# Adaptive-norm block with windowed top-k attention, Hebbian terms and gated experts

A Trainium2 kernel in raw Bass, and a series of changes to it. Each change is traced through the code, then its result is given.

The kernel works on 8 sequences of 1024 tokens in 64 chunks of 128, and each engine runs its own unrolled instruction stream. A prologue normalises x, projects queries for all tokens and computes modulation values, and it begins the routing values from token 0 of each sequence. After it, the engines walk software-pipelined steps from -3 to 67, in which one step handles different chunks at different stages. The tensor engine fills PSUM banks, the activation and vector engines empty them, and the sync queue moves operand rows, inputs and results. Counting semaphores such as pn_ready, nst_ready and d2_ready are the ordering between engines, and most buffers have one, two or four slots indexed by the chunk number.

## The inputs

The reference program's inputs, by name, type and shape:

~~~text
L0_attn_x: float32 [8, 1024, 128]
L0_attn_enc_q: float32 [8, 128, 16]
L0_attn_enc_v: float32 [8, 128, 16]
L0_attn_metric_w1: float32 [128, 64]
L0_attn_metric_b1: float32 [64]
L0_attn_metric_w2: float32 [64, 128]
L0_attn_metric_b2: float32 [128]
L0_attn_base_metric: float32 [8, 16]
L0_attn_hebb_U: float32 [8, 16, 4]
L0_attn_hebb_V: float32 [8, 4, 16]
L0_attn_decoder: float32 [128, 128]
L0_ffn_Wr: float32 [8, 128]
L0_ffn_A: float32 [8, 64, 128]
L0_ffn_Bw: float32 [8, 128, 64]
L0_c: float32 [8, 128]
L0_wmod: float32 [128, 768]
~~~

## The kernel

This version passes the check below. Parts that the changes do not touch are left out, as marked.

~~~python
from contextlib import ExitStack
import struct
import numpy as np
import concourse.bass as bass
from concourse import mybir
ALU = mybir.AluOpType
ACT = mybir.ActivationFunctionType
F32 = mybir.dt.float32
BF16 = mybir.dt.bfloat16
AX_X = mybir.AxisListType.X
P = 128
NB, T, D = 8, 1024, 128
NH, HD = 8, 16
WIN, TOPK = 64, 32
RANK = 4
NE, ER = 8, 64
NR, NG = 4, 2
TP = T + WIN
CH = P
NCH = NB * T // CH
CPB = T // CH
HALF = 512
VD = HD + 1
HW = WIN // 2
QH0 = WIN
QW = 2 * HD
B0 = WIN + QW
PW = B0 + WIN
SW = 3 * B0
NBLK = T // WIN + 1
VP = 2 * VD
NT = 17
BIG = 1e30
GONE = -3e38
KEEP = -16.0
EPS_LN = 1e-5
GATE2 = 0.2 * 0.2
C_ID = 0
C_MASK = C_ID + P
C_OWN = C_MASK + PW + 2
C_ROW = C_OWN + 2 * CH
C_SELN = C_ROW + 3
C_SELQ = C_SELN + NG * NH
C_SELE = C_SELQ + NR * HD
C_BLK = C_SELE + HD
C_EXP = C_BLK + NG * NR
C_END = C_EXP + NE * ER
# ... lines 48 to 90 left out
def adaln_block(nc, x, encq, encv, w1, b1, w2, b2, base, hebu, hebv, dec, wr, amat, bmat, cin, wmod, consts, counts, out):
    ctx = ExitStack()
    def sb(name, shape, dt=F32):
        return ctx.enter_context(nc.sbuf_tensor(name, shape, dt))
    def sem(name):
        return ctx.enter_context(nc.semaphore(name))
    with ctx:
# ... lines 98 to 184 left out
        t1 = sb("t1", [P, NH * HD])
        t2 = sb("t2", [P, NH * HD])
        osp = sb("osp", [P, 2, NH * HD])
        oT = sb("oT", [P, 2, CH])
        xs = sb("xs", [P, 4, D])
        x2 = sb("x2", [P, 2, D])
        st_c = sb("st_c", [P, 6])
        mv_c = sb("mv_c", [P, 2, 2])
        lv_c = sb("lv_c", [P, 1])
        nm_c = sb("nm_c", [P, 2])
        rs_c = sb("rs_c", [P, 2])
        n_c = sb("n_c", [P, 2, D])
        h2T = sb("h2T", [P, 2, CH])
        yo = sb("yo", [P, 2, D])
        psD = ctx.enter_context(nc.psum_tensor("psD", [P, 4, 512], F32))
        psW = ctx.enter_context(nc.psum_tensor("psW", [P, 2, 512], F32))
        psC = ctx.enter_context(nc.psum_tensor("psC", [P, 512], F32))
        psX = ctx.enter_context(nc.psum_tensor("psX", [P, 512], F32))
# ... lines 203 to 310 left out
        oT_ready = sem("oT_ready")
        att_ready = sem("att_ready")
        nm_done = sem("nm_done")
        rs_done = sem("rs_done")
        xs_in = [sem(f"xs_in{i}") for i in range(4)]
        x2_ready = sem("x2_ready")
        stc_ready = sem("stc_ready")
        mvc_ready = sem("mvc_ready")
        lnc_done = sem("lnc_done")
        nc_ready = sem("nc_ready")
        pn2_ready = sem("pn2_ready")
        h2T_ready = sem("h2T_ready")
        y_ready = sem("y_ready")
        yo_ready = sem("yo_ready")
        out_in = [sem("out_in0"), sem("out_in1")]
        def need(eng, s, value):
            if value > 0:
                eng.wait_ge(s, value)
        ROWS_IN = 16 * (NR + NG + NG)
        FIRST, LAST = -3, NCH + 3
        def steps(step, routing=None):
            for i in range(FIRST, LAST + 1):
                if routing and i <= 1:
                    routing(i)
                step(i)
        def there(k):
            return 0 <= k < NCH
        def gates_with(k):
            return k // CPB if k % CPB == 1 else None
        def expert_with(k):
            return k // CPB if k % CPB == 3 else None
        def column(k):
            return k * CH + (k // CPB) * WIN
        def new_blocks(k):
            c = k % CPB
            return [2 * c + n for n in range(3) if n or c == 0]
        block = ctx.enter_context(nc.Block())
        @block.sync
        def _(sync):
            xh = x.rearrange("(n c p) d -> p n c d", c=4, p=P)
            sync.dma_start(c_sb[:], cin).then_inc(c_in, 16)
            sync.dma_start(ident, consts[:, C_ID:C_ID + P]).then_inc(ident_in, 16)
            sync.dma_start(xp[:, 0], xh[:, 0]).then_inc(xp_in[0], 16)
            sync.dma_start(wmod_sb[:], wmod).then_inc(wmod_in, 16)
            sync.dma_start(xp[:, 1], xh[:, 1]).then_inc(xp_in[1], 16)
            sync.dma_start(encq_sb[:], encq).then_inc(wq_in, 16)
            sync.dma_start(con[:, C_MASK:C_END], consts[:, C_MASK:C_END]).then_inc(con_in, 16)
            for n in range(2, 4):
                sync.dma_start(xp[:, n], xh[:, n]).then_inc(xp_in[n], 16)
            for dst, src in ((encv_sb, encv), (w1_sb, w1), (b1_sb, b1), (w2_sb, w2), (b2_sb, b2), (base_sb, base),
                             (hebu_sb, hebu), (hebv_sb, hebv), (dec_sb, dec), (wr_sb, wr), (a_sb, amat), (b_sb, bmat)):
                sync.dma_start(dst[:], src).then_inc(wts_in, 16)
            sync.dma_start(count_f.rearrange("p (m j) -> p m j", m=2), counts).then_inc(count_in, 16)
            sync.dma_start(x0_sb[:], x.rearrange("(b t) d -> b t d", b=NB)[:, 0, :]).then_inc(wts_in, 16)
            for n0 in range(4, 2 * NB, 4):
                for u in range(4):
                    sync.wait_ge(xn_ready, n0 - 3 + u)
                    sync.dma_start(xp[:, u], xh[:, bass.ds(n0 + u, 1)].squeeze(1)).then_inc(xp_in[u], 16)
            xc = x.rearrange("(n p) d -> p n d", p=P)
            oc = out.rearrange("(n p) d -> p n d", p=P)
            def step(i):
                k = i + 3
                if there(k):
                    s, c0 = k % 2, column(k)
                    need(sync, dist_ready, k - 1)
                    for r in range(NR):
                        rows = slice(32 * r, 32 * r + HD + 1)
                        sync.dma_start(tst[rows, s], qT_all[rows, :, c0 + WIN:c0 + WIN + CH]).then_inc(rows_in[s], 16)
                    sync.wait_ge(nst_ready, k + 1)
                    sync.wait_ge(s_ready, k + 1)
                    for g in range(NG):
                        sync.dma_start(sst[HD:P:32, s, g].rearrange("p (n x) -> p n x", n=3)[:, :, 0:WIN],
                                       nst[g:NH:NG, s].rearrange("p (n x) -> p n x", n=3)).then_inc(rows_in[s], 16)
                    for g in range(NG):
                        sync.dma_start(tst[HD + 1:P:32, s, g], nst[g:NH:NG, s, WIN:3 * WIN]).then_inc(rows_in[s], 16)
                k = i + 1
                if there(k):
                    need(sync, att_ready, k - 3)
                    sync.dma_start(xs[:, k % 4], xc[:, k]).then_inc(xs_in[k % 4], 16)
                k = i - 4
                if there(k):
                    sync.wait_ge(yo_ready, k + 1)
                    sync.dma_start(oc[:, k], yo[:, k % 2]).then_inc(out_in[k % 2], 16)
            sync.wait_ge(pads_ready, 2 * NB)
            sync.wait_ge(q_ready, 4 * NB)
            sync.wait_ge(hT_ready, 2 * NB)
            sync.wait_ge(ones_set, 5)
            steps(step)
            for s in range(2):
                sync.wait_ge(out_in[s], 16 * NCH // 2)
# ... lines 401 to 403 left out
            def link(ins):
                links[0] += 1
                ins.then_inc(pool_chain, 1)
                pool.wait_ge(pool_chain, links[0])
# ... lines 408 to 528 left out
        def _(act):
# ... lines 530 to 533 left out
            def logvar(n, u):
                act.wait_ge(mv_ready, 4 * n + 4)
                nc.scalar.activation(rs_p[:, u], mv_p[:, u, :, 1], ACT.Ln, bias=bias[:, 0:1]).then_inc(lnv_p, 1)
            def invstd(n, u):
                act.wait_ge(lnv_p, n + 1)
                nc.scalar.activation(rs_p[:, u], rs_p[:, u], ACT.Exp, scale=-0.5).then_inc(rs_ready, 1)
# ... lines 540 to 546 left out
            def modulation(j):
                act.wait_ge(pmod_ready, 2 + j)
                nc.scalar.activation(modn[:, j * 384:(j + 1) * 384], psC[0:NB, 0:384], ACT.Copy).then_inc(modn_ready, 1)
            def hebbian():
                act.wait_ge(pheb_ready, 2)
                for g in range(NG):
                    nc.scalar.activation(selheb[:, g, 1], psX[:, 256 + g * 64:320 + g * 64], ACT.Copy).then_inc(selheb_ready, 1)
                for s in range(2):
                    windows = sst[:, s].rearrange("p g (n x) -> p g n x", n=3)[:, :, 0:2, QH0:B0]
                    heb = psX[:, 384:384 + NG * HD].rearrange("p (g e) -> p g e", g=NG)
                    nc.scalar.activation(windows[:, :, :, HD:QW], heb.unsqueeze(2).broadcast_to([P, NG, 2, HD]),
                                         ACT.Copy).then_inc(selheb_ready, 1)
            def columns(n):
                return bass.ds((n // 2) * TP + WIN + (n % 2) * HALF, HALF)
            def to_hT(n, u):
                b = n // 2
                act.wait_ge(pT_ready, n + 1)
                nc.scalar.activation(hT_all[:, columns(n)], psW[:, u % 2], ACT.Identity, bias=modT[:, 0, bass.ds(b, 1)],
                                     scale=modT[:, 1, bass.ds(b, 1)]).then_inc(hT_ready, 1)
            def to_q(n, u):
                for g in range(NG):
                    act.wait_ge(pq_ready, 2 * n + g + 1)
                    nc.scalar.activation(qT_all[:, g, columns(n)], psD[:, 2 * (u % 2) + g], ACT.Relu,
                                         bias=con[:, C_ROW + 2:C_ROW + 3],
                                         accum_out=qsum[:, g, u % 2, bass.ds(n // 2, 1)]).then_inc(q_ready, 1)
# ... lines 572 to 592 left out
            act.wait_ge(pm1_ready, 1)
            nc.scalar.activation(h1[:], psX[0:64, 0:NB], ACT.Gelu, bias=b1_sb[:]).then_inc(h1_ready, 1)
            act.wait_ge(p0_ready, 1)
            nc.scalar.activation(z8[:, 0:2].rearrange("p a b -> p (a b)"), psW[0:NB, 1, 0:256], ACT.Copy).then_inc(r0_act, 1)
            nc.scalar.activation(z8[:, 2], psW[0:NB, 1, 256:384], ACT.Relu).then_inc(r0_act, 1)
            act.preload_act_table_set("natural_log_exp_and_others")
            act.wait_ge(z_ready, 1)
            nc.scalar.activation(sp[:, 1], sp[:, 0], ACT.Abs).then_inc(sp_act, 1)
            act.wait_ge(sp_act, 1)
            nc.scalar.activation(sp[:, 2], sp[:, 1], ACT.Exp, scale=-1.0).then_inc(sp_act, 1)
            act.wait_ge(r0_dve, 1)
            nc.scalar.activation(s8[:, 2], s8[:, 1], ACT.Ln).then_inc(r0_act, 1)
            act.wait_ge(r0_act, 3)
            nc.scalar.activation(s8[:, 3], s8[:, 2], ACT.Exp, scale=-0.5).then_inc(r0_act, 1)
            act.wait_ge(sp_dve, 1)
            nc.scalar.activation(sp[:, 4], sp[:, 3], ACT.Ln).then_inc(sp_act, 1)
            def routing(i):
                if i == -2:
                    act.wait_ge(r0_dve, 4)
                    nc.scalar.activation(s8[:, 7, 0:1], s8[:, 6, 1:2], ACT.Ln, bias=bias[0:NB, 0:1]).then_inc(r0_act, 1)
                    act.wait_ge(r0_act, 5)
                    nc.scalar.activation(s8[:, 7, 1:2], s8[:, 7, 0:1], ACT.Exp, scale=-0.5).then_inc(r0_act, 1)
                    act.wait_ge(r0_dve, 7)
                    nc.scalar.activation(s8[:, 11], s8[:, 8], ACT.Exp, bias=s8[:, 10, 0:1]).then_inc(r0_act, 1)
            def logarithm(k):
                act.wait_ge(xT_ready, k + 1)
                need(act, w_ready, k - 1)
                if k == 0:
                    act.wait_ge(r0_pe, 3)
                nc.scalar.activation(infl[:, k % 2], pXT, ACT.Ln, bias=bias[:, 1:2]).then_inc(ln_done, 1)
            def root(k):
                e = infl[:, k % 2]
                act.wait_ge(ln_done, k + 1)
                nc.scalar.activation(e, e, ACT.Exp, scale=0.5).then_inc(root_done, 1)
            def influence(k):
                e = infl[:, k % 2]
                act.wait_ge(root_done, k + 1)
                nc.scalar.activation(e, e, ACT.Exp, scale=-1.0).then_inc(infl_ready, 1)
            def step(i):
                k = i - 4
                if there(k):
                    s = k % 2
                    act.wait_ge(mvc_ready, k + 1)
                    need(act, nc_ready, k - 1)
                    need(act, rs_done, k)
                    nc.scalar.activation(lv_c[:], mv_c[:, s, 1:2], ACT.Ln, bias=bias[:, 0:1]).then_inc(lnc_done, 1)
                    nc.scalar.activation(nm_c[:, s:s + 1], mv_c[:, s, 0:1], ACT.Copy, scale=-1.0).then_inc(nm_done, 1)
                    act.wait_ge(lnc_done, k + 1)
                    nc.scalar.activation(rs_c[:, s:s + 1], lv_c[:], ACT.Exp, scale=-0.5).then_inc(rs_done, 1)
                if there(i - 2) and i % 4 == 2:
                    four = (i - 2) // 4
                    act.wait_ge(n2_ready, 4 * four + 4)
                    need(act, rnn_ready, four)
                    nc.scalar.activation(lnn[:], n2[:, four % 2], ACT.Ln, bias=bias[:, 6:7]).then_inc(lnn_done, 1)
                    act.wait_ge(lnn_done, four + 1)
                    need(act, hsc_ready, four)
                    nc.scalar.activation(rnn[:], lnn[:], ACT.Exp, scale=-0.5).then_inc(rnn_ready, 1)
                k = i + 1
                if there(k):
                    act.wait_ge(dist_ready, k + 1)
                    need(act, pair_done, 2 * k)
                    need(act, osp_ready, k - 3)
                    nc.scalar.activation(qh[:, k % 4], pQH, ACT.Copy).then_inc(qhs_ready, 1)
                    need(act, diff_ready, k - 1)
                    need(act, xT_ready, k - 1)
                    nc.scalar.activation(key[:, k % 2].rearrange("p (h j) -> p h j", h=NH), pA, ACT.Relu).then_inc(outer_ready, 1)
                    if k == 1:
                        logarithm(0)
                        root(0)
                        influence(0)
                k = i - 2
                if there(k):
                    act.wait_ge(c_ready, k + 1)
                    need(act, osp_ready, k - 1)
                    pc = pC.rearrange("p (r v x) -> p r v x", r=4, v=2)
                    for v in range(2):
                        rows = slice(v * WIN, (v + 1) * WIN)
                        nc.scalar.activation(cst[rows, k % 2].rearrange("p (r a) e -> p r (a e)", r=4), pc[rows, :, v],
                                             ACT.Copy).then_inc(cst_ready, 1)
                k = i - 1
                if there(k):
                    act.wait_ge(dT_ready, k + 1)
                    need(act, count_ready, k)
                    nc.scalar.activation(fst[:, 0], pDT, ACT.Sign, bias=bias[:, 4:5]).then_inc(f_ready, 1)
                    nc.scalar.activation(fst[:, 1], pDT, ACT.Sign, bias=bias[:, 5:6]).then_inc(f_ready, 1)
                need(act, pnn_ready, min(i + 3, NCH))
                need(act, pn_ready, min(i + 4, NCH))
# ... lines 680 to 691 left out
                if there(k):
                    s = k % 2
                    need(act, rows_in[s], ROWS_IN * (k // 2))
                    nc.scalar.activation(nst[:, s], pN, ACT.Copy).then_inc(nst_ready, 1)
                k = i + 2
                if there(k):
                    need(act, gat_ready, k // 4 - 1)
                    need(act, rnn_ready, k // 4 - 1)
                    nc.scalar.activation(n2[:, k // 4 % 2, k % 4 * NH:(k % 4 + 1) * NH], pNN, ACT.Copy,
                                         scale=-2.0).then_inc(n2_ready, 1)
                k = i - 4
                if there(k):
                    b = k // CPB
                    act.wait_ge(pn2_ready, k + 1)
                    act.wait_ge(att_ready, min(k + 2, NCH))
                    need(act, y_ready, k - 1)
                    nc.scalar.activation(h2T[:, k % 2], pN2, ACT.Identity, bias=modT[:, 3, b:b + 1],
                                         scale=modT[:, 4, b:b + 1]).then_inc(h2T_ready, 1)
                k = i - 3
                if there(k):
                    act.wait_ge(att_ready, k + 1)
                    need(act, y_ready, k - 1)
                    nc.scalar.activation(x2[:, k % 2], pAtt, ACT.Copy).then_inc(x2_ready, 1)
                k = i + 1
                if there(k):
                    act.wait_ge(d2_ready, k + 1)
                    if k:
                        act.wait_ge(dist_ready, min(k + 2, NCH))
                    need(act, pair_done, 2 * k)
                    high = key[:, k % 2].rearrange("p (h u j) -> p h u j", h=NH, u=2)[:, :, 1]
                    nc.scalar.activation(pHi, high, ACT.Copy, scale=-1.0).then_inc(hi_ready, 1)
                    if k:
                        logarithm(k)
                if there(i):
                    act.wait_ge(picked, 6 * i + 6)
                    need(act, w_ready, i)
                    if i == 0:
                        act.wait_ge(top_set, 2)
                    nc.scalar.activation(pHigh, top[:, 1].rearrange("p h n -> p (h n)"), ACT.Copy,
                                         scale=-1.0).then_inc(high_done, 1)
                k = i + 1
                if there(k) and k:
                    root(k)
                k = i - 4
                if there(k):
                    act.wait_ge(y_ready, k + 1)
                    need(act, po_ready, min(k + 3, NCH))
                    need(act, out_in[k % 2], 16 * (k // 2))
                    nc.scalar.activation(yo[:, k % 2], pY, ACT.Copy).then_inc(yo_ready, 1)
                k = i - 2
                if there(k):
                    act.wait_ge(po_ready, k + 1)
                    need(act, att_ready, k - 1)
                    nc.scalar.activation(oT[:, k % 2], pO, ACT.Copy).then_inc(oT_ready, 1)
                k = i + 1
                if there(k) and k:
# ... lines 748 to 750 left out
        def _(dve):
            links = [0]
            def link(ins):
                links[0] += 1
                ins.then_inc(dve_chain, 1)
                dve.wait_ge(dve_chain, links[0])
            v = nc.vector
            def stats(n, u):
                dve.wait_ge(xp_in[u], 16 * (n // 4) + 16)
                for c in range(4):
                    v.bn_stats(st_p[:, u, c], xp[:, u, c]).then_inc(st_ready, 1)
                for c in range(4):
                    dve.wait_ge(st_ready, 4 * n + c + 1)
                    v.bn_aggr(mv_p[:, u, c], st_p[:, u, c]).then_inc(mv_ready, 1)
            def normalise(n, u):
                dve.wait_ge(rs_ready, n + 1)
                need(dve, pT_ready, n - 1)
                for c in range(4):
                    last = v.tensor_scalar(xn[:, u % 2, c], xp[:, u, c], mv_p[:, u, c, 0:1],
                                           rs_p[:, u, c:c + 1], ALU.subtract, ALU.mult)
                last.then_inc(xn_ready, 1)
            def every_8th(b):
                dve.wait_ge(q_ready, 4 * b + 4)
                v.tensor_reduce(qsum8[:, :, bass.ds(b, 1)], qT_all[:, :, bass.ds(b * TP + WIN, T // 8, step=8)],
                                AX_X, ALU.add).then_inc(qsum8_ready, 1)
# ... lines 776 to 837 left out
            link(v.tensor_reduce(s8[:, 0], z8[:, 3].rearrange(h3, h=NH), AX_X, ALU.add))
            v.tensor_scalar(s8[:, 1], s8[:, 0], 1e-18, None, ALU.max).then_inc(r0_dve, 1)
            link(v.tensor_scalar(s8[:, 4], s8[:, 0], GATE2, 0.1, ALU.is_gt, ALU.mult))
            dve.wait_ge(sp_act, 2)
            v.tensor_scalar(sp[:, 3], sp[:, 2], 1.0, None, ALU.add).then_inc(sp_dve, 1)
            dve.wait_ge(sp_dve, 1)
            link(v.tensor_scalar(sp[:, 5], sp[:, 3], -1.0, None, ALU.add))
# ... lines 845 to 852 left out
            v.tensor_scalar(aS[:].rearrange("p g b -> p (g b)"), sp[:, 7], con[:, C_ROW:C_ROW + 1],
                            con[:, C_ROW + 1:C_ROW + 2], ALU.mult, ALU.add).then_inc(aS_ready, 1)
            dve.wait_ge(r0_act, 4)
            link(v.tensor_tensor(s8[:, 5], s8[:, 4], s8[:, 3], ALU.mult))
            link(v.tensor_tensor(z8[:, 4].rearrange(h3, h=NH), hb0.rearrange(h3, h=NH),
                                 s8[:, 5].unsqueeze(2).broadcast_to([NB, NH, HD]), ALU.mult))
            total = TOPK * float(np.exp(-np.sqrt(1e-8)))
            link(v.scalar_tensor_tensor(out=z8[:, 5], in0=v0, scalar=total / (total + 1e-8), in1=z8[:, 4],
                                        op0=ALU.mult, op1=ALU.add))
            v.tensor_tensor(z8[:, 6], z8[:, 5], q0, ALU.mult).then_inc(r0_dve, 1)
            dve.wait_ge(r0_pe, 1)
            v.tensor_copy(o0T[:], psX[:, 128:128 + NB]).then_inc(r0_dve, 1)
            dve.wait_ge(r0_pe, 2)
            link(v.tensor_tensor(z8[:, 7], psX[0:NB, 256:384], gn[:, 0], ALU.mult))
            link(v.tensor_tensor(z8[:, 7], z8[:, 7], x0_sb[:], ALU.add))
            link(v.bn_stats(s8[:, 9, 0:6], z8[:, 7]))
            v.bn_aggr(s8[:, 6, 0:2], s8[:, 9, 0:6]).then_inc(r0_dve, 1)
            dve.wait_ge(r0_act, 6)
            v.tensor_scalar(z8[:, 8], z8[:, 7], s8[:, 6, 0:1], s8[:, 7, 1:2], ALU.subtract, ALU.mult).then_inc(r0_dve, 1)
            dve.wait_ge(r0_pe, 3)
            link(v.tensor_tensor(h0T[:], psX[:, 136:136 + NB], modT[:, 4], ALU.mult))
            v.tensor_tensor(h0T[:], h0T[:], modT[:, 3], ALU.add).then_inc(r0_dve, 1)
            def routing(i):
                if i == -1:
                    dve.wait_ge(r0_pe, 4)
                    lg = s8[:, 8]
                    link(v.tensor_copy(lg, psX[0:NB, 144:144 + NE]))
                    link(v.max(s8[:, 9], lg))
                    v.tensor_scalar(s8[:, 10, 0:1], s8[:, 9, 0:1], -1.0, None, ALU.mult).then_inc(r0_dve, 1)
                    link(v.tensor_scalar(s8[:, 12], lg, s8[:, 9, 1:2], None, ALU.is_gt))
                    link(v.tensor_scalar(s8[:, 13], lg, s8[:, 9, 1:2], None, ALU.is_equal))
                    link(v.tensor_copy(s8[:, 14], s8[:, 13]))
                    for sh in (1, 2, 4):
                        link(v.tensor_copy(s8[:, 15], s8[:, 14]))
                        link(v.tensor_tensor(s8[:, 14, sh:NE], s8[:, 14, sh:NE], s8[:, 15, 0:NE - sh], ALU.add))
            def expert_gates():
                link(v.tensor_reduce(s8[:, 16, 0:1], s8[:, 12], AX_X, ALU.add))
                link(v.tensor_scalar(s8[:, 16, 1:2], s8[:, 16, 0:1], -1.0, 2.0, ALU.mult, ALU.add))
                link(v.tensor_scalar(s8[:, 17], s8[:, 14], s8[:, 16, 1:2], None, ALU.is_le))
                link(v.tensor_tensor(s8[:, 17], s8[:, 17], s8[:, 13], ALU.mult))
                link(v.tensor_tensor(s8[:, 17], s8[:, 17], s8[:, 12], ALU.add))
                dve.wait_ge(r0_act, 7)
                link(v.tensor_tensor(s8[:, 18], s8[:, 11], s8[:, 17], ALU.mult))
                link(v.tensor_reduce(s8[:, 19, 0:1], s8[:, 18], AX_X, ALU.add))
                link(v.reciprocal(s8[:, 19, 1:2], s8[:, 19, 0:1]))
                v.tensor_scalar(s8[:, 20], s8[:, 18], s8[:, 19, 1:2], None, ALU.mult).then_inc(r0_dve, 1)
            def gates(b):
                halves = "p (g x) -> p g x"
                v.tensor_tensor(dec_b[:, b].rearrange(halves, g=NG), dec_sb[:].rearrange(halves, g=NG), pGate[0],
                                ALU.mult).then_inc(gatew_ready, 1)
                v.tensor_copy(g_b[:, b].rearrange(halves, g=NG), pGate[1]).then_inc(gatew_ready, 1)
            def expert(b):
                g = g_b[:, b].rearrange("p (g x) -> p g x", g=NG)
                dve.wait_ge(gatew_ready, 2 * b + 2)
                v.tensor_tensor(g, g, pGate[2], ALU.mult).then_inc(gb_ready, 1)
            def pick(rnd, u):
                where = slice(8 * rnd + 1, 8 * rnd + 9)
                for h in range(NH):
                    last = v.max(top[:, u, h, where], low_high[:, u, h])
                last.then_inc(picked, 1)
            def drop(u):
                for h in range(NH):
                    last = v.match_replace(low_high[:, u, h], top[:, u, h, 1:9], low_high[:, u, h], GONE)
                last.then_inc(picked, 1)
            def spread_gates():
                dve.wait_ge(r0_pe, 6)
                v.tensor_copy(gate_er[:].rearrange("p k b -> p (k b)"), psX[:, 160:160 + 4 * NB]).then_inc(r0_dve, 1)
            def pairs(k):
                lo = key[:, k % 2].rearrange("p (h u j) -> p h u j", h=NH, u=2)[:, :, 0]
                dve.wait_ge(hi_ready, k + 1)
                need(dve, picked, 6 * k - 1)
                v.scalar_tensor_tensor(out=low_high[:, 0], in0=pHi, scalar=-1.0, in1=lo, op0=ALU.mult,
                                       op1=ALU.min).then_inc(pair_done, 1)
                need(dve, picked, 6 * k)
                v.scalar_tensor_tensor(out=low_high[:, 1], in0=lo, scalar=-1.0, in1=pHi, op0=ALU.mult,
                                       op1=ALU.min).then_inc(pair_done, 1)
            def step(i):
                if there(i):
                    dve.wait_ge(pair_done, 2 * i + 1)
                    need(dve, theta_ready, i)
                    pick(0, 0)
                    dve.wait_ge(pair_done, 2 * i + 2)
                    pick(0, 1)
                    dve.wait_ge(picked, 6 * i + 1)
                    drop(0)
                k = i + 1
                if there(k):
                    dve.wait_ge(outer_ready, k + 1)
                    if gates_with(k) is not None:
                        gates(gates_with(k))
                    if expert_with(k) is not None:
                        expert(expert_with(k))
                    e = key[:, k % 2].rearrange("p (h j) -> p h j", h=NH)
                    v.scalar_tensor_tensor(out=e, in0=pB, scalar=0.0, in1=e, op0=ALU.max, op1=ALU.min).then_inc(d2_ready, 1)
                    if k == 0:
                        expert_gates()
                k = i - 2
                if there(k):
                    dve.wait_ge(cst_ready, 2 * k + 2)
                    v.reciprocal(rden[:, k % 2], cst[:, k % 2, :, HD]).then_inc(rden_ready, 1)
                if i == 0:
                    spread_gates()
# ... lines 955 to 958 left out
                if there(k):
                    dve.wait_ge(count_ready, k + 1)
                    dve.wait_ge(infl_ready, k + 1)
                    need(dve, c_ready, k - 1)
                    v.scalar_tensor_tensor(out=wab[:, k % 2, 0], in0=pZ, scalar=KEEP, in1=infl[:, k % 2], op0=ALU.is_ge,
                                           op1=ALU.mult).then_inc(w_ready, 1)
                if there(i):
                    dve.wait_ge(picked, 6 * i + 3)
                    pick(1, 0)
                k = i - 3
                if there(k):
                    dve.wait_ge(x2_ready, k + 1)
                    need(dve, mvc_ready, k)
                    v.bn_stats(st_c[:], x2[:, k % 2]).then_inc(stc_ready, 1)
                if there(i):
                    dve.wait_ge(picked, 6 * i + 4)
                    pick(1, 1)
                if there(k):
                    dve.wait_ge(stc_ready, k + 1)
                    need(dve, nc_ready, k - 1)
                    v.bn_aggr(mv_c[:, k % 2], st_c[:]).then_inc(mvc_ready, 1)
                if there(i + 1):
                    pairs(i + 1)
                if i == -1:
                    dve.wait_ge(r0_pe, 5)
                    v.tensor_copy(gateT[:], psX[0:NE, 152:152 + NB]).then_inc(r0_dve, 1)
                if there(i):
                    dve.wait_ge(high_done, i + 1)
                    need(dve, diff_ready, i - 1)
                    v.tensor_tensor_scan(meet[:, i % 2].rearrange("p h n -> p (h n)"), pHigh,
                                         top[:, 0].rearrange("p h n -> p (h n)"), BIG, ALU.min, ALU.max).then_inc(theta_ready, 1)
            steps(step, routing)
        @block.tensor
        def _(pe):
            mm = nc.tensor.matmul
            pe.wait_ge(warm_set, 1)
            for n in range(14):
                mm(psC[0:1, :], warm[:, 0:1], warm[:], start=True, stop=True)
            pe.wait_ge(sil_ready, 1)
            pe.wait_ge(wmod_in, 16)
            for j in range(6):
                last = mm(psC[:, j * NB:(j + 1) * NB], wmod_sb[:, j * D:(j + 1) * D], sil[:], start=True, stop=True)
            last.then_inc(pmod_ready, 1)
            pe.wait_ge(ident_in, 16)
            def to_pT(n, u):
                pe.wait_ge(xn_ready, n + 1)
                need(pe, hT_ready, n - 1)
                for c in range(4):
                    last = nc.tensor.transpose(psW[:, u % 2, c * P:(c + 1) * P], xn[:, u % 2, c], ident)
                last.then_inc(pT_ready, 1)
            def to_pq(n, u):
                pe.wait_ge(hT_ready, n + 1)
                for g in range(NG):
                    mm(psD[:, 2 * (u % 2) + g], encq_sb[:, g],
                       hT_all[:, bass.ds((n // 2) * TP + WIN + (n % 2) * HALF, HALF)],
                       start=True, stop=True).then_inc(pq_ready, 1)
            def modulation(j):
                pe.wait_ge(modT_ready, 1)
                need(pe, modn_ready, j)
                mm(psC[0:NB, 0:384], sil[:], wmod_sb[:, j * 384:(j + 1) * 384], start=True, stop=True).then_inc(pmod_ready, 1)
            def hebbian():
                pe.wait_ge(diag_ready, 2 * NG)
                for g in range(NG):
                    mm(psX[:, 384 + g * HD:384 + (g + 1) * HD], udiag[:, g].rearrange("k r e -> k (r e)"), hebv_sb[:],
                       start=True, stop=True)
                    mm(psX[:, 256 + g * 64:320 + g * 64], udiag[:, g].rearrange("k r e -> k (r e)"),
                       vdiag[:, g].rearrange("k r e -> k (r e)"), start=True, stop=True).then_inc(pheb_ready, 1)
            to_pT(0, 0)
            to_pT(1, 1)
            pe.wait_ge(wq_in, 16)
            to_pq(0, 0)
            for n0 in range(1, 2 * NB - 4, 4):
                for u in range(4):
                    to_pT(n0 + u + 1, u)
                    to_pq(n0 + u, u + 1)
                    if n0 == 5 and u < 2:
                        modulation(u)
                    if n0 == 5 and u == 2:
                        hebbian()
            for n in range(2 * NB - 3, 2 * NB):
                if n + 1 < 2 * NB:
                    to_pT(n + 1, n + 1)
                to_pq(n, n)
            def keep_clock(bank, width, times):
                for _ in range(times):
                    mm(bank[0:1, 0:NG * width].rearrange("p (g x) -> p g x", g=NG), ident_bf[:, 0:1],
                       mask_bf[:, 0:width].unsqueeze(1).broadcast_to([P, NG, width]), start=True, stop=True)
            pe.wait_ge(bf_set, 3)
            pe.wait_ge(modT_ready, 1)
            keep_clock(psC, PW, 14)
            pe.wait_ge(wts_in, 16 * 13)
# ... lines 1050 to 1056 left out
            for g in range(NG):
                o = psW[0:NB, 1, 0:256].rearrange("p (a r g e) -> p a r g e", a=2, r=NR, g=NG)[:, :, :, g]
                mm(o, qT_all[:, g, first], selheb[:, g].rearrange("p a (r e) -> p a r e", r=NR), start=True, stop=True)
            mm(psW[0:NB, 1, 256:384], hT_all[:, first], encv_sb[:], start=True, stop=True).then_inc(p0_ready, 1)
            pe.wait_ge(h1_ready, 1)
            for g in range(NG):
# ... lines 1063 to 1067 left out
            def routing_front():
                pe.wait_ge(z_ready, 1)
                pe.wait_ge(r0_dve, 2)
                nc.tensor.transpose(psX[:, 128:128 + NB], z8[:, 6], con[0:NB, 0:NB]).then_inc(r0_pe, 1)
                pe.wait_ge(r0_dve, 3)
                mm(psX[0:NB, 256:384], o0T[:], dec_sb[:], start=True, stop=True).then_inc(r0_pe, 1)
            def routing_logits():
                pe.wait_ge(r0_dve, 5)
                nc.tensor.transpose(psX[:, 136:136 + NB], z8[:, 8], con[0:NB, 0:NB]).then_inc(r0_pe, 1)
                pe.wait_ge(r0_dve, 6)
                mm(psX[0:NB, 144:144 + NE], h0T[:], wr_sb[:], start=True, stop=True).then_inc(r0_pe, 1)
            def routing_turn():
                pe.wait_ge(r0_dve, 8)
                nc.tensor.transpose(psX[0:NE, 152:152 + NB], s8[:, 20], con[0:NB, 0:NB]).then_inc(r0_pe, 1)
            def routing_spread():
                pe.wait_ge(r0_dve, 9)
                for kt in range(4):
                    last = mm(psX[:, 160 + kt * NB:160 + (kt + 1) * NB], con[0:NE, C_EXP + kt * P:C_EXP + (kt + 1) * P],
                              gateT[:], start=True, stop=True)
                last.then_inc(r0_pe, 1)
            encv_a = encv_sb[:].rearrange("p (r a e) -> p a r e", r=4, a=2)
            def bank_of(r):
                return psD[:, r].rearrange("p (g x) -> p g x", g=NG)
            def masks(r):
                mm(bank_of(r)[:, :, 0:PW], ident_bf[:], mask_bf[:, 0:PW].unsqueeze(1).broadcast_to([P, NG, PW]), start=True,
                   stop=False, skip_group_check=True)
            def distances(s):
                for g in range(NG):
                    for r in range(NR):
                        strip = slice(32 * r, 32 * r + HD + 2)
                        for late in range(2):
                            toks = slice(late * WIN, (late + 1) * WIN)
                            last = mm(bank_of(r)[toks, g, 0:PW], tst[strip, s, g, toks], sst[strip, s, g, late * B0:late * B0 + PW],
                                      start=False, stop=(g == NG - 1), skip_group_check=True)
                return last
            def gate_rows(b):
                for u in range(2):
                    last = mm(pGate[u], con[0:NB, b:b + 1].broadcast_to([NB, P]), gn[:, u].rearrange("b (g x) -> b g x", g=NG),
                              start=False, stop=True, skip_group_check=True)
                return last
            def expert_sum(b):
                pe.wait_ge(bsc_ready, b + 1)
                for kt in range(4):
                    mm(pGate[2], a_sb[:, kt], bsc[:, kt].rearrange("p (g x) -> p g x", g=NG), start=False, stop=False,
                       skip_group_check=True)
                return mm(pGate[2], ident, ident.rearrange("p (g x) -> p g x", g=NG), start=False, stop=True,
                          skip_group_check=True)
            def drained(times):
                if times:
                    pe.wait_ge(pair_done, 2 * NCH)
                    keep_clock(psD[:, 0], PW, times)
            def step(i):
                k = i - 2
                if there(k):
# ... lines 1122 to 1125 left out
                    def context(part, values, first):
                        for r in range(4):
                            o = pC[:, r * 2 * VP:(r + 1) * 2 * VP].rearrange("p (v x) -> p v x", v=2)
                            done = mm(o, wab[:, k % 2, part, r * P:(r + 1) * P], values[:, :, r], start=first and r == 0,
                                      stop=not first, skip_group_check=True)
                        return done
                    pe.wait_ge(w_ready, k + 1)
                    context(0, vst[:, blk:blk + 2], True)
                    pe.wait_ge(vdif_ready, k + 1)
# ... lines 1135 to 1157 left out
                    last.then_inc(v_ready, 1)
                k = i + 3
                if k == 0:
                    pe.wait_ge(selm_ready, 2)
                if there(k):
                    need(pe, n2_ready, k - 1)
                    need(pe, nst_ready, k)
                    pe.wait_ge(opnd_ready, k + 1)
                    for g in range(NG):
                        last = mm(pN, selm[:, k // CPB, g], sqs[:, g], start=(g == 0), stop=(g == NG - 1))
                    last.then_inc(pn_ready, 1)
                k = i + 2
                if there(k):
                    pe.wait_ge(nst_ready, k + 1)
                    mm(pNN, nst[:, k % 2, WIN:3 * WIN], con[0:2 * NH, C_ID + NH:C_ID + 2 * NH], start=True,
                       stop=True).then_inc(pnn_ready, 1)
                if i == -3:
                    routing_front()
                    keep_clock(psC, PW, 8)
                if i == -2:
                    routing_logits()
                    keep_clock(psC, PW, 4)
                if i == -1:
                    routing_turn()
                    keep_clock(psC, PW, 8)
                if i == 0:
                    keep_clock(psC, PW, 12)
                k = i + 2
                if there(k):
                    need(pe, d2_ready, k)
                    if k == 1:
                        pe.wait_ge(pair_done, 2)
                    for r in range(NR):
                        masks(r)
                drained({NCH - 1: 3, NCH: 3}.get(i, 0))
                k = i - 1
                if there(k):
                    pe.wait_ge(f_ready, 2 * k + 2)
                    mm(pZ, count_bf[:, 0], fst[:, 0], start=True, stop=False)
                    mm(pZ, count_bf[:, 1], fst[:, 1], start=False, stop=True).then_inc(count_ready, 1)
                drained({NCH + 2: 2, NCH + 3: 6}.get(i, 0))
                k = i - 4
                if there(k):
                    pe.wait_ge(nc_ready, k + 1)
                    need(pe, oT_ready, min(k + 2, NCH))
                    need(pe, yo_ready, k)
# ... lines 1204 to 1206 left out
                if there(k):
# ... lines 1208 to 1210 left out
                    pe.wait_ge(gatew_ready, 2 * (k // CPB) + 1)
                    mm(pAtt, ident, xs[:, k % 4], start=True, stop=False)
                    mm(pAtt, oT[:, k % 2], dec_b[:, k // CPB], start=False, stop=True).then_inc(att_ready, 1)
                k = i + 2
                if there(k):
                    pe.wait_ge(rows_in[k % 2], ROWS_IN * (k // 2) + ROWS_IN)
                    last = distances(k % 2)
                    if gates_with(k) is not None:
                        last = gate_rows(gates_with(k))
                    if expert_with(k) is not None:
                        last = expert_sum(expert_with(k))
                    last.then_inc(dist_ready, 1)
                k = i + 1
                if there(k):
                    pe.wait_ge(d2_ready, k + 1)
                    need(pe, vst_ready, 2 * (k - 1))
                    pe.wait_ge(nst_ready, min(k + 3, NCH))
                    pe.wait_ge(n2_ready, min(k + 2, NCH))
                    for r in range(4):
                        last = nc.tensor.transpose(pXT[:, r * P:(r + 1) * P], key[:, k % 2, r * P:(r + 1) * P], ident)
                    last.then_inc(xT_ready, 1)
                if i == -1:
                    routing_spread()
# ... lines 1234 to 1249 left out
def kernel(**inputs):
# ... lines 1251 to 1253 left out
    def padded(w):
        w = w.reshape(w.shape[:-1] + (NR, NG, HD))
        w = np.moveaxis(w, -2, -3)
        w = np.pad(w, [(0, 0)] * (w.ndim - 1) + [(0, 32 - HD)])
        return w.reshape(w.shape[:-3] + (NG, P))
# ... lines 1259 to 1281 left out
    args = [nc.dram_tensor(k, v.shape, F32, kind="ExternalInput").ap() for k, v in arrays.items()]
    args.append(nc.dram_tensor("out_0", (NB * T, D), F32, kind="ExternalOutput").ap())
# ... lines 1284 to 1287 left out
~~~

## The check

Each version is built for the chip and then run in the instruction-level simulator with its race detector on. The run must end, and the outputs must be finite and agree with the reference within bounds. A version can fail by a data race (a PSUM bank conflict among them), a semaphore race, a deadlock, NaN or inf, wrong values, a read of memory that it has not written, or a refusal by the build. The simulator fills memory that was never written with NaN and refuses most reads of bytes that still belong to an earlier tile.

## Change 1, to the kernel above

~~~diff
--- before.py
+++ after.py
@@ -188,8 +188,9 @@
         oT = sb("oT", [P, 2, CH])
         xs = sb("xs", [P, 4, D])
         x2 = sb("x2", [P, 2, D])
-        st_c = sb("st_c", [P, 6])
-        mv_c = sb("mv_c", [P, 2, 2])
+        sum_c = sb("sum_c", [P, 1])
+        dev_c = sb("dev_c", [P, D])
+        ssq_c = sb("ssq_c", [P, 1])
         lv_c = sb("lv_c", [P, 1])
         nm_c = sb("nm_c", [P, 2])
         rs_c = sb("rs_c", [P, 2])
@@ -314,8 +315,7 @@
         rs_done = sem("rs_done")
         xs_in = [sem(f"xs_in{i}") for i in range(4)]
         x2_ready = sem("x2_ready")
-        stc_ready = sem("stc_ready")
-        mvc_ready = sem("mvc_ready")
+        ssq_done = sem("ssq_done")
         lnc_done = sem("lnc_done")
         nc_ready = sem("nc_ready")
         pn2_ready = sem("pn2_ready")
@@ -629,16 +629,6 @@
                 act.wait_ge(root_done, k + 1)
                 nc.scalar.activation(e, e, ACT.Exp, scale=-1.0).then_inc(infl_ready, 1)
             def step(i):
-                k = i - 4
-                if there(k):
-                    s = k % 2
-                    act.wait_ge(mvc_ready, k + 1)
-                    need(act, nc_ready, k - 1)
-                    need(act, rs_done, k)
-                    nc.scalar.activation(lv_c[:], mv_c[:, s, 1:2], ACT.Ln, bias=bias[:, 0:1]).then_inc(lnc_done, 1)
-                    nc.scalar.activation(nm_c[:, s:s + 1], mv_c[:, s, 0:1], ACT.Copy, scale=-1.0).then_inc(nm_done, 1)
-                    act.wait_ge(lnc_done, k + 1)
-                    nc.scalar.activation(rs_c[:, s:s + 1], lv_c[:], ACT.Exp, scale=-0.5).then_inc(rs_done, 1)
                 if there(i - 2) and i % 4 == 2:
                     four = (i - 2) // 4
                     act.wait_ge(n2_ready, 4 * four + 4)
@@ -656,10 +646,6 @@
                     need(act, diff_ready, k - 1)
                     need(act, xT_ready, k - 1)
                     nc.scalar.activation(key[:, k % 2].rearrange("p (h j) -> p h j", h=NH), pA, ACT.Relu).then_inc(outer_ready, 1)
-                    if k == 1:
-                        logarithm(0)
-                        root(0)
-                        influence(0)
                 k = i - 2
                 if there(k):
                     act.wait_ge(c_ready, k + 1)
@@ -720,8 +706,14 @@
                     need(act, pair_done, 2 * k)
                     high = key[:, k % 2].rearrange("p (h u j) -> p h u j", h=NH, u=2)[:, :, 1]
                     nc.scalar.activation(pHi, high, ACT.Copy, scale=-1.0).then_inc(hi_ready, 1)
-                    if k:
-                        logarithm(k)
+                    e = infl[:, k % 2]
+                    if k == 0:
+                        act.wait_ge(r0_pe, 3)
+                    act.wait_ge(xT_ready, k + 1)
+                    need(act, w_ready, k - 1)
+                    nc.scalar.activation(e, pXT, ACT.Ln, bias=bias[:, 1:2]).then_inc(ln_done, 1)
+                    act.wait_ge(ln_done, k + 1)
+                    nc.scalar.activation(e, e, ACT.Exp, scale=0.5).then_inc(root_done, 1)
                 if there(i):
                     act.wait_ge(picked, 6 * i + 6)
                     need(act, w_ready, i)
@@ -965,18 +957,9 @@
                 if there(i):
                     dve.wait_ge(picked, 6 * i + 3)
                     pick(1, 0)
-                k = i - 3
-                if there(k):
-                    dve.wait_ge(x2_ready, k + 1)
-                    need(dve, mvc_ready, k)
-                    v.bn_stats(st_c[:], x2[:, k % 2]).then_inc(stc_ready, 1)
                 if there(i):
                     dve.wait_ge(picked, 6 * i + 4)
                     pick(1, 1)
-                if there(k):
-                    dve.wait_ge(stc_ready, k + 1)
-                    need(dve, nc_ready, k - 1)
-                    v.bn_aggr(mv_c[:, k % 2], st_c[:]).then_inc(mvc_ready, 1)
                 if there(i + 1):
                     pairs(i + 1)
                 if i == -1:
@@ -992,7 +975,7 @@
         def _(pe):
             mm = nc.tensor.matmul
             pe.wait_ge(warm_set, 1)
-            for n in range(14):
+            for n in range(26):
                 mm(psC[0:1, :], warm[:, 0:1], warm[:], start=True, stop=True)
             pe.wait_ge(sil_ready, 1)
             pe.wait_ge(wmod_in, 16)
~~~

The change removes the mvc_ready statistics chain from the activation and vector streams, declares sum_c, dev_c, ssq_c and ssq_done, puts Ln and root work inline after hi_ready, drops the special calls for chunk 0, and lengthens the warm-up. Two things are to be checked: whether nm_done and rs_done still advance for every chunk, and whether each infl half gets Ln, root and influence exactly once.

The removed block at `k = i - 4` raised nm_done and rs_done once per chunk. The diff declares sum_c, dev_c, ssq_c and ssq_done but adds no instruction that uses them or raises these two counts. That is a fault, but chunk 0 would have raised them only in step 4.

The inline code issues Ln and the root for k = i + 1 behind hi_ready, while `if there(k) and k:` with `root(k)` still stands further down the step. In step 0, k is 1. The inline root rewrites infl[:, 1] in place and increments root_done. Then root(1) waits for ln_done 2, already reached, and reads infl[:, 1]. No wait on root_done orders that read behind the write, although the kernel puts a semaphore between the links of this chain on one engine.

This is a race, and a second Exp with scale 0.5 would spoil the values on a chip too. Chunk 0 also loses `influence(0)`, but infl_ready can first rise only behind root(1), so the race is met earlier.

Verdict: it fails with a data race.

Result: the version failed with a data race.

~~~text
RaceCondition: Single-core race (core 0)
READ(z8_all) without proper synchronization with prior op WRITE(z8_all) which is Activation instruction #116, but this READ is only synchronized with Activation instructions through #115.
Prior Instruction I-3214 : ACT Activation wait:S[ln_done]>=2 out=[dt.float32@z8_all_set+512:[[1152, 128], [1, 512]]] in=[dt.float32@z8_all_set+512:[[1152, 128], [1, 512]], 0, 0.5, 0] func=ActivationFunctionType.Exp  update:S[root_done]++1
Current Instruction I-3219 : ACT Activation wait:S[ln_done]>=2 out=[dt.float32@z8_all_set+512:[[1152, 128], [1, 512]]] in=[dt.float32@z8_all_set+512:[[1152, 128], [1, 512]], 0, 0.5, 0] func=ActivationFunctionType.Exp  update:S[root_done]++1
~~~

## Change 2, to the kernel above

~~~diff
--- before.py
+++ after.py
@@ -188,8 +188,9 @@
         oT = sb("oT", [P, 2, CH])
         xs = sb("xs", [P, 4, D])
         x2 = sb("x2", [P, 2, D])
-        st_c = sb("st_c", [P, 6])
-        mv_c = sb("mv_c", [P, 2, 2])
+        sum_c = sb("sum_c", [P, 1])
+        dev_c = sb("dev_c", [P, D])
+        ssq_c = sb("ssq_c", [P, 1])
         lv_c = sb("lv_c", [P, 1])
         nm_c = sb("nm_c", [P, 2])
         rs_c = sb("rs_c", [P, 2])
@@ -314,8 +315,7 @@
         rs_done = sem("rs_done")
         xs_in = [sem(f"xs_in{i}") for i in range(4)]
         x2_ready = sem("x2_ready")
-        stc_ready = sem("stc_ready")
-        mvc_ready = sem("mvc_ready")
+        ssq_done = sem("ssq_done")
         lnc_done = sem("lnc_done")
         nc_ready = sem("nc_ready")
         pn2_ready = sem("pn2_ready")
@@ -629,16 +629,6 @@
                 act.wait_ge(root_done, k + 1)
                 nc.scalar.activation(e, e, ACT.Exp, scale=-1.0).then_inc(infl_ready, 1)
             def step(i):
-                k = i - 4
-                if there(k):
-                    s = k % 2
-                    act.wait_ge(mvc_ready, k + 1)
-                    need(act, nc_ready, k - 1)
-                    need(act, rs_done, k)
-                    nc.scalar.activation(lv_c[:], mv_c[:, s, 1:2], ACT.Ln, bias=bias[:, 0:1]).then_inc(lnc_done, 1)
-                    nc.scalar.activation(nm_c[:, s:s + 1], mv_c[:, s, 0:1], ACT.Copy, scale=-1.0).then_inc(nm_done, 1)
-                    act.wait_ge(lnc_done, k + 1)
-                    nc.scalar.activation(rs_c[:, s:s + 1], lv_c[:], ACT.Exp, scale=-0.5).then_inc(rs_done, 1)
                 if there(i - 2) and i % 4 == 2:
                     four = (i - 2) // 4
                     act.wait_ge(n2_ready, 4 * four + 4)
@@ -709,9 +699,20 @@
                                          scale=modT[:, 4, b:b + 1]).then_inc(h2T_ready, 1)
                 k = i - 3
                 if there(k):
+                    s = k % 2
                     act.wait_ge(att_ready, k + 1)
                     need(act, y_ready, k - 1)
-                    nc.scalar.activation(x2[:, k % 2], pAtt, ACT.Copy).then_inc(x2_ready, 1)
+                    need(act, rs_done, k)
+                    nc.scalar.activation(x2[:, s], pAtt, ACT.Copy, accum_out=sum_c[:]).then_inc(x2_ready, 1)
+                    act.wait_ge(x2_ready, k + 1)
+                    nc.scalar.activation(nm_c[:, s:s + 1], sum_c[:], ACT.Copy, scale=-1.0 / D).then_inc(nm_done, 1)
+                    act.wait_ge(nm_done, k + 1)
+                    nc.scalar.activation(dev_c[:], x2[:, s], ACT.Square, bias=nm_c[:, s:s + 1],
+                                         accum_out=ssq_c[:]).then_inc(ssq_done, 1)
+                    act.wait_ge(ssq_done, k + 1)
+                    nc.scalar.activation(lv_c[:], ssq_c[:], ACT.Ln, bias=bias[:, 0:1], scale=1.0 / D).then_inc(lnc_done, 1)
+                    act.wait_ge(lnc_done, k + 1)
+                    nc.scalar.activation(rs_c[:, s:s + 1], lv_c[:], ACT.Exp, scale=-0.5).then_inc(rs_done, 1)
                 k = i + 1
                 if there(k):
                     act.wait_ge(d2_ready, k + 1)
@@ -965,18 +966,9 @@
                 if there(i):
                     dve.wait_ge(picked, 6 * i + 3)
                     pick(1, 0)
-                k = i - 3
-                if there(k):
-                    dve.wait_ge(x2_ready, k + 1)
-                    need(dve, mvc_ready, k)
-                    v.bn_stats(st_c[:], x2[:, k % 2]).then_inc(stc_ready, 1)
                 if there(i):
                     dve.wait_ge(picked, 6 * i + 4)
                     pick(1, 1)
-                if there(k):
-                    dve.wait_ge(stc_ready, k + 1)
-                    need(dve, nc_ready, k - 1)
-                    v.bn_aggr(mv_c[:, k % 2], st_c[:]).then_inc(mvc_ready, 1)
                 if there(i + 1):
                     pairs(i + 1)
                 if i == -1:
@@ -992,7 +984,7 @@
         def _(pe):
             mm = nc.tensor.matmul
             pe.wait_ge(warm_set, 1)
-            for n in range(14):
+            for n in range(26):
                 mm(psC[0:1, :], warm[:, 0:1], warm[:], start=True, stop=True)
             pe.wait_ge(sil_ready, 1)
             pe.wait_ge(wmod_in, 16)
@@ -1161,7 +1153,6 @@
                     pe.wait_ge(selm_ready, 2)
                 if there(k):
                     need(pe, n2_ready, k - 1)
-                    need(pe, nst_ready, k)
                     pe.wait_ge(opnd_ready, k + 1)
                     for g in range(NG):
                         last = mm(pN, selm[:, k // CPB, g], sqs[:, g], start=(g == 0), stop=(g == NG - 1))
@@ -1173,22 +1164,15 @@
                        stop=True).then_inc(pnn_ready, 1)
                 if i == -3:
                     routing_front()
+                    keep_clock(psC, PW, 6)
+                    routing_logits()
+                if i == -2:
                     keep_clock(psC, PW, 8)
-                if i == -2:
-                    routing_logits()
-                    keep_clock(psC, PW, 4)
                 if i == -1:
                     routing_turn()
                     keep_clock(psC, PW, 8)
                 if i == 0:
                     keep_clock(psC, PW, 12)
-                k = i + 2
-                if there(k):
-                    need(pe, d2_ready, k)
-                    if k == 1:
-                        pe.wait_ge(pair_done, 2)
-                    for r in range(NR):
-                        masks(r)
                 drained({NCH - 1: 3, NCH: 3}.get(i, 0))
                 k = i - 1
                 if there(k):
@@ -1214,6 +1198,11 @@
                 k = i + 2
                 if there(k):
                     pe.wait_ge(rows_in[k % 2], ROWS_IN * (k // 2) + ROWS_IN)
+                    need(pe, d2_ready, k)
+                    if k == 1:
+                        pe.wait_ge(pair_done, 2)
+                    for r in range(NR):
+                        masks(r)
                     last = distances(k % 2)
                     if gates_with(k) is not None:
                         last = gate_rows(gates_with(k))
~~~

The change computes the second normalisation's statistics on the activation engine with accum_out, drops the nst_ready wait before pN, moves routing_logits a step earlier and masks beside distances, and lengthens the warm-up. Two things are to be checked: whether pN is copied into nst before each next overwrite, and whether nm_c and rs_c are rewritten only after n_c's computation has read them.

Step i of the activation engine copies chunk i + 3 out of pN, behind `need(act, pn_ready, min(i + 4, NCH))`. Chunk 1's matmuls follow routing_logits, which waits for r0_dve 5. That increment follows `dve.wait_ge(r0_act, 6)`, and the sixth r0_act is an Exp in the activation engine's routing(-2), issued after step -3 and its copy of chunk 0. The Trainium skill (PSUM) calls ScalarE's queue a strict FIFO, so the copy is through. For chunk 2, n2_ready 1 stands behind the copy of chunk 1 on that queue. From chunk 3 on, the preceding step's transposes waited for nst_ready k. Every overwrite is ordered.

Chunk k's statistics are issued in step k + 3. Earlier in that step the h2T activation for chunk k - 1 waits for pn2_ready k, and the tensor engine fills that pN2 behind nc_ready k. So n_c is finished through chunk k - 1, while slot k % 2 held chunk k - 2. The wait can be met, since chunk k - 1's rs_c was issued one step earlier.

Verdict: it passes the check.

Result: the version passed the check.

## Change 3, to the kernel above

~~~diff
--- before.py
+++ after.py
@@ -992,7 +992,7 @@
         def _(pe):
             mm = nc.tensor.matmul
             pe.wait_ge(warm_set, 1)
-            for n in range(14):
+            for n in range(26):
                 mm(psC[0:1, :], warm[:, 0:1], warm[:], start=True, stop=True)
             pe.wait_ge(sil_ready, 1)
             pe.wait_ge(wmod_in, 16)
@@ -1161,7 +1161,6 @@
                     pe.wait_ge(selm_ready, 2)
                 if there(k):
                     need(pe, n2_ready, k - 1)
-                    need(pe, nst_ready, k)
                     pe.wait_ge(opnd_ready, k + 1)
                     for g in range(NG):
                         last = mm(pN, selm[:, k // CPB, g], sqs[:, g], start=(g == 0), stop=(g == NG - 1))
@@ -1173,22 +1172,15 @@
                        stop=True).then_inc(pnn_ready, 1)
                 if i == -3:
                     routing_front()
+                    keep_clock(psC, PW, 6)
+                    routing_logits()
+                if i == -2:
                     keep_clock(psC, PW, 8)
-                if i == -2:
-                    routing_logits()
-                    keep_clock(psC, PW, 4)
                 if i == -1:
                     routing_turn()
                     keep_clock(psC, PW, 8)
                 if i == 0:
                     keep_clock(psC, PW, 12)
-                k = i + 2
-                if there(k):
-                    need(pe, d2_ready, k)
-                    if k == 1:
-                        pe.wait_ge(pair_done, 2)
-                    for r in range(NR):
-                        masks(r)
                 drained({NCH - 1: 3, NCH: 3}.get(i, 0))
                 k = i - 1
                 if there(k):
@@ -1214,6 +1206,11 @@
                 k = i + 2
                 if there(k):
                     pe.wait_ge(rows_in[k % 2], ROWS_IN * (k // 2) + ROWS_IN)
+                    need(pe, d2_ready, k)
+                    if k == 1:
+                        pe.wait_ge(pair_done, 2)
+                    for r in range(NR):
+                        masks(r)
                     last = distances(k % 2)
                     if gates_with(k) is not None:
                         last = gate_rows(gates_with(k))
~~~

The change lengthens the warm-up, drops the nst_ready wait before the pN matmuls, moves routing_logits into step -3 and puts masks directly before distances. Two things are to be checked: whether the remaining waits order every copy of pN into nst before the next pN write, and whether the r0_dve counts awaited in routing_logits can be reached while the tensor engine stays in step -3.

Activation step i copies chunk i + 3 out of pN, since `need(act, pn_ready, min(i + 4, NCH))` asks for that chunk's count. For chunk 1 the tensor engine has passed r0_dve 5 in step -3. The vector engine raises it behind r0_act 6, an Exp in routing(-2) that follows the copy of chunk 0 on ScalarE's FIFO queue. For chunk 2, `need(pe, n2_ready, k - 1)` asks for 1, raised behind the copy of chunk 1 in activation step -2. For k of 3 and more, `pe.wait_ge(nst_ready, min(k + 3, NCH))` in the preceding step asked for exactly the new chunk's k. No copy is overtaken.

routing_front gives r0_pe 2, and the vector engine answers with r0_dve 4. The activation engine reaches routing(-2) after pn_ready 1, which the tensor engine served above routing_front. It raises r0_act 5 and 6; r0_dve 5 follows, the transpose gives r0_pe 3, and r0_dve 6 follows that. The vector engine issues both before its `steps`, so nothing from the tensor engine's step -2 is needed.

Verdict: it passes the check.

Result: the version passed the check.

## Change 4, on top of change 3

~~~diff
--- before.py
+++ after.py
@@ -992,7 +992,7 @@
         def _(pe):
             mm = nc.tensor.matmul
             pe.wait_ge(warm_set, 1)
-            for n in range(26):
+            for n in range(14):
                 mm(psC[0:1, :], warm[:, 0:1], warm[:], start=True, stop=True)
             pe.wait_ge(sil_ready, 1)
             pe.wait_ge(wmod_in, 16)
~~~

The change shortens the opening run of warm matmuls into psC from 26 to 14 and touches nothing else. Two things are to be checked: whether the copy of pN into nst precedes the next pN write by semaphores and not by the time the warm-up takes, and whether no semaphore count or psC reader depends on the number of warm matmuls.

pN is copied by activation step i for chunk i + 3, behind `need(act, pn_ready, min(i + 4, NCH))`. Before chunk 1 is written, routing_logits in step -3 has waited for r0_dve 5, which follows r0_act 6. That sixth count is an Exp in routing(-2), behind step -3's copy of chunk 0 on ScalarE's FIFO queue. Before chunk 2, n2_ready 1 comes from an activation queued behind the copy of chunk 1. Before each chunk k from 3 on, the previous step's transposes waited for nst_ready k. All of these are semaphore counts, so the warm-up's length has no part in the order.

The loop `for n in range(14):` issues matmuls without then_inc, so no count depends on it. Each has start=True and overwrites `psC[0:1, :]` with the same product, so 14 leave the same bytes as 26. The six products that raise pmod_ready to 1, and the `psC[0:NB, 0:384]` products awaited as 2 and 3, again start with start=True, and the activation copies of the latter wait for 2 and 3.

Verdict: it passes the check.

Result: the version passed the check.

## Change 5, on top of change 2

~~~diff
--- before.py
+++ after.py
@@ -1153,6 +1153,7 @@
                     pe.wait_ge(selm_ready, 2)
                 if there(k):
                     need(pe, n2_ready, k - 1)
+                    need(pe, nst_ready, k)
                     pe.wait_ge(opnd_ready, k + 1)
                     for g in range(NG):
                         last = mm(pN, selm[:, k // CPB, g], sqs[:, g], start=(g == 0), stop=(g == NG - 1))
@@ -1164,15 +1165,22 @@
                        stop=True).then_inc(pnn_ready, 1)
                 if i == -3:
                     routing_front()
-                    keep_clock(psC, PW, 6)
+                    keep_clock(psC, PW, 8)
+                if i == -2:
                     routing_logits()
-                if i == -2:
-                    keep_clock(psC, PW, 8)
+                    keep_clock(psC, PW, 4)
                 if i == -1:
                     routing_turn()
                     keep_clock(psC, PW, 8)
                 if i == 0:
                     keep_clock(psC, PW, 12)
+                k = i + 2
+                if there(k):
+                    need(pe, d2_ready, k)
+                    if k == 1:
+                        pe.wait_ge(pair_done, 2)
+                    for r in range(NR):
+                        masks(r)
                 drained({NCH - 1: 3, NCH: 3}.get(i, 0))
                 k = i - 1
                 if there(k):
@@ -1198,11 +1206,6 @@
                 k = i + 2
                 if there(k):
                     pe.wait_ge(rows_in[k % 2], ROWS_IN * (k // 2) + ROWS_IN)
-                    need(pe, d2_ready, k)
-                    if k == 1:
-                        pe.wait_ge(pair_done, 2)
-                    for r in range(NR):
-                        masks(r)
                     last = distances(k % 2)
                     if gates_with(k) is not None:
                         last = gate_rows(gates_with(k))
~~~

The change restores the nst_ready wait before pN, the original places of routing_logits and masks and the keep_clock counts, while keeping the accum_out statistics on the activation engine. Two things are to be checked: whether nm_c and rs_c are rewritten only after n_c's computation has read them, and whether each of sum_c, ssq_c and lv_c is complete before its reader and read before its next write.

Chunk k's nm_c and rs_c are written in activation step k + 3, into slot k % 2, which last held chunk k - 2. Earlier in that step the h2T activation handles chunk k - 1 and waits for pn2_ready k. The tensor engine fills pN2 for chunk k - 1 behind `pe.wait_ge(nc_ready, k + 1)`, which is nc_ready k there. So n_c is complete through chunk k - 1 when either slot is rewritten. Chunk k - 1's statistics were issued in step k + 2, so the wait can be met.

sum_c is written with x2 and read behind `act.wait_ge(x2_ready, k + 1)`. The Square reads nm_c behind nm_done k + 1, the Ln reads ssq_c behind ssq_done k + 1, and the Exp reads lv_c behind lnc_done k + 1. Each link thus waits for the whole previous one. The next chunk's first write waits through `need(act, rs_done, k)` for the Exp that ends the preceding chain, so sum_c, ssq_c and lv_c have been read by then. The restored nst_ready wait also puts each pN write behind the previous chunk's copy.

Verdict: it passes the check.

Result: the version passed the check.

## Change 6, on top of change 5

~~~diff
--- before.py
+++ after.py
@@ -983,15 +983,16 @@
         @block.tensor
         def _(pe):
             mm = nc.tensor.matmul
-            pe.wait_ge(warm_set, 1)
-            for n in range(26):
-                mm(psC[0:1, :], warm[:, 0:1], warm[:], start=True, stop=True)
             pe.wait_ge(sil_ready, 1)
-            pe.wait_ge(wmod_in, 16)
             for j in range(6):
                 last = mm(psC[:, j * NB:(j + 1) * NB], wmod_sb[:, j * D:(j + 1) * D], sil[:], start=True, stop=True)
             last.then_inc(pmod_ready, 1)
-            pe.wait_ge(ident_in, 16)
+            for j in range(2):
+                last = mm(psW[0:NB, j, 0:384], sil[:], wmod_sb[:, j * 384:(j + 1) * 384], start=True, stop=True)
+            last.then_inc(pmod_ready, 1)
+            pe.wait_ge(con_in, 16)
+            pe.wait_ge(wq_in, 16)
+            pe.wait_ge(modn_ready, 2)
             def to_pT(n, u):
                 pe.wait_ge(xn_ready, n + 1)
                 need(pe, hT_ready, n - 1)
@@ -1004,29 +1005,19 @@
                     mm(psD[:, 2 * (u % 2) + g], encq_sb[:, g],
                        hT_all[:, bass.ds((n // 2) * TP + WIN + (n % 2) * HALF, HALF)],
                        start=True, stop=True).then_inc(pq_ready, 1)
-            def modulation(j):
-                pe.wait_ge(modT_ready, 1)
-                need(pe, modn_ready, j)
-                mm(psC[0:NB, 0:384], sil[:], wmod_sb[:, j * 384:(j + 1) * 384], start=True, stop=True).then_inc(pmod_ready, 1)
-            def hebbian():
-                pe.wait_ge(diag_ready, 2 * NG)
-                for g in range(NG):
-                    mm(psX[:, 384 + g * HD:384 + (g + 1) * HD], udiag[:, g].rearrange("k r e -> k (r e)"), hebv_sb[:],
-                       start=True, stop=True)
-                    mm(psX[:, 256 + g * 64:320 + g * 64], udiag[:, g].rearrange("k r e -> k (r e)"),
-                       vdiag[:, g].rearrange("k r e -> k (r e)"), start=True, stop=True).then_inc(pheb_ready, 1)
             to_pT(0, 0)
             to_pT(1, 1)
-            pe.wait_ge(wq_in, 16)
+            pe.wait_ge(diag_ready, 2 * NG)
+            for g in range(NG):
+                mm(psX[:, 384 + g * HD:384 + (g + 1) * HD], udiag[:, g].rearrange("k r e -> k (r e)"), hebv_sb[:],
+                   start=True, stop=True)
+                mm(psX[:, 256 + g * 64:320 + g * 64], udiag[:, g].rearrange("k r e -> k (r e)"),
+                   vdiag[:, g].rearrange("k r e -> k (r e)"), start=True, stop=True).then_inc(pheb_ready, 1)
             to_pq(0, 0)
             for n0 in range(1, 2 * NB - 4, 4):
                 for u in range(4):
                     to_pT(n0 + u + 1, u)
                     to_pq(n0 + u, u + 1)
-                    if n0 == 5 and u < 2:
-                        modulation(u)
-                    if n0 == 5 and u == 2:
-                        hebbian()
             for n in range(2 * NB - 3, 2 * NB):
                 if n + 1 < 2 * NB:
                     to_pT(n + 1, n + 1)
~~~

The change removes the warm-up and the warm_set and wmod_in waits, writes the modulation products into psW at the start, replaces the ident_in wait with con_in, wq_in and modn_ready waits, and moves the hebbian matmuls earlier. Two things are to be checked: whether the pmod_ready counts and bank match what the activation engine's modulation awaits and reads, and whether wmod_sb and ident have landed before their first reads.

pmod_ready gets one increment from the six products and one from the two psW products, 2 in all. The activation engine's modulation(j) waits for 2 + j and reads `psC[0:NB, 0:384]`, while the new products lie in psW. modulation(1) needs 3, which modulation on the tensor engine used to supply. The tensor engine stands at `pe.wait_ge(modn_ready, 2)`, whose second increment comes from modulation(1). That circle cannot open, and the bank is wrong too.

The tensor engine meets an earlier fault. Its first wait is `pe.wait_ge(sil_ready, 1)`, and the next instruction is a matmul on wmod_sb. The transfer into wmod_sb announces itself through wmod_in, whose wait is gone; sil_ready speaks of sil. The waits for con_in and wq_in stand below all eight matmuls that read wmod_sb.

The first matmul can thus read wmod_sb while it is still unwritten, before the modn_ready circle or any use of ident is reached.

Verdict: it reads memory that it has not written, or goes out of bounds.

Result: the version read memory that it had not written, or went out of bounds.

~~~text
RuntimeError: Attempt to read data for sbuf tensor wmod_sb (id: 21) accessed memory that's uninitialized
~~~
